# A change to a kernel

A Trainium2 kernel in raw Bass. Each change is traced through the code before it is run; then its result is given, and at the end why.

## The inputs

From the reference program:

~~~python
kernel_name = 'mk_adaln_d2_jaxref_r8_752c05'
~~~

The reference program's inputs, by name, type and shape:

~~~text
L0_attn_x: float32 [8, 512, 128]
L0_attn_in_proj_w: float32 [772, 128]
L0_attn_conv_w: float32 [512, 4]
L0_attn_conv_b: float32 [512]
L0_attn_dt_bias: float32 [4]
L0_attn_A_log: float32 [4]
L0_attn_D: float32 [4]
L0_attn_norm_w: float32 [256]
L0_attn_out_proj_w: float32 [128, 256]
L0_ffn_gate_w: float32 [8, 128]
L0_ffn_W1: float32 [8, 128, 128]
L0_ffn_b1: float32 [8, 128]
L0_ffn_W2: float32 [8, 128, 128]
L0_ffn_b2: float32 [8, 128]
L0_c: float32 [8, 128]
L0_wmod: float32 [128, 768]
L1_attn_Wq: float32 [128, 128]
L1_attn_bq: float32 [128]
L1_attn_Wk: float32 [128, 128]
L1_attn_bk: float32 [128]
L1_attn_Wv: float32 [128, 128]
L1_attn_bv: float32 [128]
L1_attn_Wo: float32 [128, 128]
L1_attn_bo: float32 [128]
L1_ffn_Wr: float32 [8, 128]
L1_ffn_br: float32 [8]
L1_ffn_W1: float32 [8, 512, 128]
L1_ffn_b1: float32 [8, 512]
L1_ffn_W2: float32 [8, 128, 512]
L1_ffn_b2: float32 [8, 128]
L1_ffn_gamma: float32 [128]
L1_ffn_beta: float32 [128]
L1_c: float32 [8, 128]
L1_wmod: float32 [128, 768]
~~~

## The kernel

This version passes the check below. Parts that the changes do not touch are left out, as marked.

~~~python
from contextlib import ExitStack
import concourse.bass as bass
from concourse import mybir
P = 128
F32 = mybir.dt.float32
F32R = mybir.dt.float32r
I32 = mybir.dt.int32
U32 = mybir.dt.uint32
ALU = mybir.AluOpType
ACT = mybir.ActivationFunctionType
AX = mybir.AxisListType
NB = 8
SEQ = 512
NC = SEQ // P
NT = NB * NC
D = 128
DI = 256
NH = 4
HD = DI // NH
NTAP = 4
NE = 8
FF = 512
NG = FF // P
EPS = 1e-5
CAP = int(1.25 * NB * SEQ / NE)
NTOK = NB * SEQ
REGION = NTOK + P
TILES = 2 * NTOK // P + NE
ROW = D + 4
class Chip:
    def __init__(self, nc, a, ctx):
        self.nc, self.a, self.ctx = nc, a, ctx
        self.bank = [ctx.enter_context(nc.psum_tensor(f"bank{i}", [P, 512], F32)) for i in range(8)]
        self.S = {}
        self.base = {}
        self.retired = []
        sb = lambda name, shape, dt=F32: ctx.enter_context(nc.sbuf_tensor(name, shape, dt))
# ... lines 38 to 43 left out
        self.mod = sb("mod", [P, 2, 6, NB])
        self.rows = sb("rows", [P, NB, 6, D])
        self.gate_rows = self.rows[:, :, 3:6, :].rearrange("p b k d -> p k b d")
        self.mod_rows = nc.dram_tensor("mod_rows", (NB, 6 * D), F32).ap()
        self.lg = sb("lg", [P, NT, NE])
# ... lines 49 to 53 left out
        self.queue = nc.dram_tensor("queue", (NE * REGION + NE * P, ROW), F32).ap()
        self.results = nc.dram_tensor("results", (2 * NTOK + 2 * NE * P, D), F32).ap()
# ... lines 56 to 60 left out
        self.br = sb("br", [P, NE])
    def expert_weights(self, ctx):
        sb = lambda name, shape: ctx.enter_context(self.nc.sbuf_tensor(name, shape, F32))
        self.w1 = sb("w1", [P, NE, FF + NG])
        self.w2 = sb("w2", [P, NE, NG, D])
        self.b2 = sb("b2", [P, NE, D])
        self.gamma, self.beta = sb("gamma", [P, D]), sb("beta", [P, D])
        self.gg, self.gb = sb("gg", [P, NB, D]), sb("gb", [P, NB, D])
    def sems(self, names, counting_on=()):
        for n in names:
            self.S[n] = self.ctx.enter_context(self.nc.semaphore(n))
        for n in counting_on:
            old, stands_at = self.retired.pop(0) if self.retired else (None, 0)
            self.S[n] = self.S[old] if old else self.ctx.enter_context(self.nc.semaphore(n))
            self.base[n] = stands_at
    def wait(self, e, name, n):
        if not isinstance(n, int) or n > 0:
            e.wait_ge(self.S[name], n + self.base[name] if name in self.base else n)
    def alone(self, e, s):
        if not isinstance(s, int):
            e.nop(nofuse=True)
def bc3(ap, n, m):
    return ap.rearrange("p (h o) -> p h o", o=1).broadcast_to([P, n, m])
def mixer(nc, k, a):
    x, h_all, ident, mod, lg, bank, S, rows = k.x, k.h_all, k.ident, k.mod, k.lg, k.bank, k.S, k.rows
    half_neg, eps, wait = k.half_neg, k.eps, k.wait
    RES_G, RES_B, GA0, GB0, GA1, GB1 = range(6)
    ROOT_EPS = 16.0 * EPS ** 0.5
    with ExitStack() as ctx:
        def sb(name, shape, dt=F32):
            return ctx.enter_context(nc.sbuf_tensor(name, shape, dt))
# ... lines 92 to 113 left out
        W = 2 * 6 * D
# ... lines 115 to 127 left out
        BEGIN, END = -2 * NC - 2, NT + 4
        chunk = lambda t: 0 <= t < NT
        def slots(body):
            for s in range(BEGIN, END):
                body(s, s // NC, s % NC)
# ... lines 133 to 157 left out
        def hv(ap):
            return ap.rearrange("p (h o) -> p h o", h=NH)
        def over_rows(ap, n):
            return ap.rearrange("p (o d) -> p o d", o=1).broadcast_to([P, n, D])
# ... lines 162 to 200 left out
            def body(s, b, c):
                if s == -7:
                    pool.wait_ge(S["w_in2"], 16 * 6)
                    for i in range(2):
                        ins = g_.tensor_scalar(wo[:, i, :], wo[:, i, :], norm_w[:, i:i + 1], None, ALU.mult)
                    ins.then_inc(S["set_pool"], 1)
                    for i in range(2):
                        ins = g_.tensor_tensor(diag_d[:, i, :], ident[:], d_bc[:, i * P:i * P + P], ALU.mult)
                    ins.then_inc(S["set_diag"], 1)
                t = s - 1
                if chunk(t) and t % NC in (1, 2):
                    wait(pool, "s_state", n_y(t))
                    wait(pool, "o_r", seventh["cum", t // NC] + 1)
                    wait(pool, "s_state", n_y(t))
                    at = (t % NC) * NH
                    g_.tensor_tensor(hv(state_d[:]), hv(state[:]), bc3(ctot[:, (t // NC) % 2, 1, at:at + NH], NH, HD), ALU.mult).then_inc(S["s_sd"], 1)
                if b + 1 < NB and c == 3 and b >= -1:
                    f = b + 1
                    pool.wait_ge(S[f"rows_in{f}"], 16)
                    pool.wait_ge(S["set_pool"], 2)
                    if f >= 2:
                        wait(pool, "o_w", seventh["out", NC * (f - 1) + 1] + 1)
                    g_.tensor_tensor(wo_g[:, f % 2], wo[:], over_rows(rows[:, f, GA0, :], 2), ALU.mult).then_inc(S["s_wog"], 1)
                t = s - 3
                if chunk(t):
                    wait(pool, "l2_ve", t + 1)
                    wait(pool, "l2_xn", t - 1)
                    g_.tensor_tensor(rs2[:, t % 2, :], ve2[:], half_neg[:, 0:1], ALU.pow).then_inc(S["l2_rs"], 1)
                t = s - 1
                if chunk(t):
                    wait(pool, "s_ss", t + 1)
                    wait(pool, "o_x", t - 1)
                    g_.tensor_tensor(rr[:, t % 2, :], ss[:, t % 2, :], half_neg[:, 0:1], ALU.pow).then_inc(S["s_rr"], 1)
                if b >= -1 and b + 1 < NB and c > 0:
                    f = b + 1
                    wait(pool, "l1_xn", f + 1)
                    if c == 1:
                        pool.wait_ge(S[f"rows_in{f}"], 16)
                        wait(pool, "res_x", f)
                        g_.tensor_tensor(rt[:], xn1[:, f % 2], over_rows(rows[:, f, RES_G, :], NC), ALU.mult).then_inc(S["res_1"], 1)
                    elif c == 2:
                        wait(pool, "res_1", f + 1)
                        g_.tensor_tensor(rt[:], rt[:], over_rows(rows[:, f, RES_B, :], NC), ALU.add).then_inc(S["res_2"], 1)
                    else:
                        wait(pool, "res_2", f + 1)
                        g_.tensor_tensor(x[:, f * NC:f * NC + NC, :], x[:, f * NC:f * NC + NC, :], rt[:], ALU.add).then_inc(S["res_x"], 1)
                g = b + 3
                if g < NB and c == 2:
                    wait(pool, "l1_ve", g + 1)
                    wait(pool, "l1_nm", g)
                    wait(pool, "l1_xn", g)
                    g_.tensor_tensor(rs1[:], ve1[:], half_neg[:], ALU.pow).then_inc(S["l1_rs"], 1)
# ... lines 253 to 262 left out
            def z_leaves(f, i):
                n = ring["z", f, i]
                wait(act, "f_mm", n + 1)
                wait(act, "d_raw", f)
                if f == 1:
                    wait(act, "w_mul", NTAP)
                if f >= 2:
                    wait(act, "s_yz", NC * (f - 2) + i + 1)
                ac.activation(dtr[:, i * NH:i * NH + NH], bank[n % 2][:, DI:DI + NH], ACT.Copy)
                ac.activation(zs[:, f % 2, i, :], bank[n % 2][:, 0:DI], ACT.Silu).then_inc(S["f_ev"], 1)
# ... lines 273 to 367 left out
        def _(dve):
            v = nc.vector
            n = [0]
            def step(ins):
                n[0] += 1
                ins.then_inc(S["c_gate"], 1)
                dve.wait_ge(S["c_gate"], n[0])
            def body(s, b, c):
# ... lines 376 to 435 left out
                    v.tensor_tensor(hv(xdt[:, s % 2, :]), hv(bank[2][:, 0:DI]), bc3(dt[:, q, c * NH:c * NH + NH], NH, HD), ALU.mult).then_inc(S["s_xdt"], 1)
# ... lines 437 to 535 left out
                if front and c == 1:
                    wait(dve, "d_ln", f + 1)
                    wait(dve, "s_xdt", NC * (f - 1) if f >= 1 else 0)
                    v.scalar_tensor_tensor(out=dt[:, f % 2, :], in0=dtw[:], scalar=0.0, in1=dtl[:], op0=ALU.max, op1=ALU.add).then_inc(S["d_dt"], 1)
                if chunk(t):
# ... lines 541 to 547 left out
                if chunk(s - 4):
                    wait(dve, "o_r", seventh["out", s] + 1)
                    v.max(mx[:, s % 2, :], lg[:, s - 4, :]).then_inc(S["r_mx"], 1)
                if chunk(t):
                    wait(dve, "l2_ag", t + 1)
# ... lines 553 to 559 left out
                if chunk(s - 4):
                    wait(dve, "r_mx", s - 3)
                    v.max_index(mi[:, s - 4, :], mx[:, s % 2, :], lg[:, s - 4, :]).then_inc(S["r_mi"], 1)
            slots(body)
            dve.wait_ge(S["r_mi"], NT)
# ... lines 565 to 573 left out
            def split3(dst, l_hi, l_lo, r_hi, r_lo, first, last):
                t_.matmul(dst, l_hi, r_hi, start=first, stop=False)
                t_.matmul(dst, l_lo, r_hi, start=False, stop=False)
                return t_.matmul(dst, l_hi, r_lo, start=False, stop=last)
            def z(f, i):
                n = ring["z", f, i]
                wait(pe, "f_ev", n - 1)
                wait(pe, "h_lo", f + 1)
                wait(pe, "w_lo", 1)
                at = slice(3 + i * P, 3 + i * P + P)
                split3(bank[n % 2][:, 0:DI + NH], h_hi[:, f % 2, at], h_lo[:, f % 2, at], wz_hi[:], wz_lo[:], True, True).then_inc(S["f_mm"], 1)
            def conv(f, c, taps):
                n = ring["conv", f, c]
                wait(pe, "f_ev", n - 1)
                wait(pe, "w_lo", NTAP + 1)
                for j in taps:
                    mm = split3(bank[n % 2][:], wc_hi[:, j, c * P:c * P + P], wc_lo[:, j, c * P:c * P + P],
                                h_hi[:, f % 2, j:j + SEQ], h_lo[:, f % 2, j:j + SEQ], j == 0, j == NTAP - 1)
                if taps[-1] == NTAP - 1:
                    mm.then_inc(S["f_mm"], 1)
# ... lines 594 to 707 left out
def l0_experts(nc, k, a):
    x, h_all, ones, lg, ix, bank, S = k.x, k.h_all, k.ones, k.lg, k.ix, k.bank, k.S
    wait, alone = k.wait, k.alone
    k.sems(("g_step", "g_cnt", "g_flag", "g_in", "g_sh", "g_exp", "g_comb", "g_hmm", "g_hev", "g_ymm", "g_acc", "g_gated", "g_x"))
    with ExitStack() as ctx:
        sb = lambda name, shape, dt=F32: ctx.enter_context(nc.sbuf_tensor(name, shape, dt))
# ... lines 714 to 719 left out
        def any_expert_kept(e):
            e.wait_ge(S["g_flag"], 1)
            return e.value_load(flag[0:1, 0:1], min_val=0, max_val=1) != 0
        @block.vector
        def _(dve):
            v = nc.vector
            n = [0]
            def step(ins):
                n[0] += 1
                ins.then_inc(S["g_step"], 1)
                dve.wait_ge(S["g_step"], n[0])
# ... lines 731 to 739 left out
            with dve.If(any_expert_kept(dve)):
                step(v.tensor_reduce(peak[:], lg[:], AX.X, ALU.max))
                v.tensor_tensor(ex[:], lg[:], bc3(peak[:], NT, NE), ALU.subtract).then_inc(S["g_sh"], 1)
                dve.wait_ge(S["g_exp"], 1)
                step(v.tensor_reduce(total[:], ex[:], AX.X, ALU.add))
# ... lines 745 to 767 left out
        def _(sp):
            with sp.If(any_expert_kept(sp)):
                for dst, key in ((w1, "g_w1"), (w2, "g_w2"), (b1, "g_b1"), (b2, "g_b2")):
                    sp.dma_start(dst[:], a[key]).then_inc(S["g_in"], 16)
                sp.wait_ge(S["g_in"], 64)
# ... lines 773 to 776 left out
                def sequence(b):
                    wait(pool, "g_acc", (b + 1) * NE * NC)
                    wait(pool, "g_x", b)
                    alone(pool, b)
                    for c in range(NC):
                        ins = g.tensor_tensor(gated[:, c, :], acc[:, 0, c, :], k.gate_rows[:, 0, b, :], ALU.mult)
                    ins.then_inc(S["g_gated"], 1)
                    wait(pool, "g_gated", b + 1)
                    alone(pool, b)
                    g.tensor_tensor(x[:, bass.ds(b * NC, NC), :], x[:, bass.ds(b * NC, NC), :], gated[:], ALU.add).then_inc(S["g_x"], 1)
# ... lines 787 to 790 left out
        def _(act):
            ac = nc.scalar
            with act.If(any_expert_kept(act)):
                act.wait_ge(S["g_sh"], 1)
                ac.activation(ex[:], ex[:], ACT.Exp).then_inc(S["g_exp"], 1)
                act.wait_ge(S["g_in"], 64)
                def sequence(b):
                    for e in range(NE):
                        wait(act, "g_hmm", b * NE + e + 1)
                        alone(act, b)
                        ac.activation(ht[:, e % 2, :], bank[e % 2][:], ACT.Relu, bias=b1[:, e:e + 1]).then_inc(S["g_hev"], 1)
                sequence(0)
                with act.Fori(1, NB) as b:
# ... lines 804 to 811 left out
                def hidden(b, e):
                    wait(pe, "g_hev", b * NE + e)
                    t_.matmul(bank[e % 2][:], w1[:, e, :], h_all[:, b, :], start=True, stop=True).then_inc(S["g_hmm"], 1)
                def sequence(b):
                    hidden(b, 0)
                    for e in range(NE):
                        wait(pe, "g_hev", b * NE + e + 1)
                        wait(pe, "g_acc", (b * NE + e) * NC)
                        for c in range(NC):
                            y = bank[4 + e % 2][:, c * P:c * P + P]
                            t_.matmul(y, ht[:, e % 2, c * P:c * P + P], w2[:, e, :], start=True, stop=False)
                            mm = t_.matmul(y, ones[0:1, :], b2[:, e, :], start=False, stop=True)
                        mm.then_inc(S["g_ymm"], 1)
                        if e + 1 < NE:
                            hidden(b, e + 1)
# ... lines 827 to 829 left out
def layer1(nc, k, a, out):
    x, h_all, ident, mod, ones, bank, S, w1, w2, b2, gg, gb = k.x, k.h_all, k.ident, k.mod, k.ones, k.bank, k.S, k.w1, k.w2, k.b2, k.gg, k.gb
    wait = k.wait
    UN = 8
    USED = 2 * NTOK // P + NE - 1
    k.sems(("l_in", "q_queued", "a_set", "e_step", "e_tab", "e_out")
           + tuple(f"tile_in{i}" for i in range(UN)) + tuple(f"y_out{i}" for i in range(UN)) + tuple(f"y_in{b}" for b in range(NB)),
           counting_on=("u_mm", "u_act", "u_dve", "v_gate", "a_stats", "a_mv", "a_ve", "a_rs", "a_nm", "a_xn",
            "sc_mm", "sc_max", "sc_exp", "p_t", "p_act", "p_dve", "p_rinv", "pv_mm", "x_new",
            "b_stats", "b_mv", "b_ve", "b_rs", "b_xn", "q_max", "q_at", "q_diff", "q_exp", "q_mask", "q_ms", "q_base",
            "q_rank", "q_mr", "q_pos", "q_wa", "q_w0", "q_w1", "f_cnt",
            "x_t", "x_ev", "w_cp", "h_mm", "ht_a", "ht_d", "y_mm", "y_ev", "y_sc",
            "t_sum", "f_stats", "f_mv", "f_ve", "f_rs", "f_nm", "f_n", "f_x", "f_gg", "f_g", "f_x2"))
    with ExitStack() as ctx:
        sb = lambda name, shape, dt=F32: ctx.enter_context(nc.sbuf_tensor(name, shape, dt))
        wq, wk, wv, wo = (k.attn_w[:, i, :] for i in range(4))
        wvT = sb("wvT", [P, P]); bvT = sb("bvT", [P, P]); wvo = sb("wvo", [P, D]); bvo = sb("bvo", [P, D]); bq = sb("bq", [P, 1])
        wvg = sb("wvg", [P, 2, D]); bvg = sb("bvg", [P, 2, D])
        st_a = sb("st_a", [P, NC, 6]); mv_a = sb("mv_a", [P, NC, 2]); ve_a = sb("ve_a", [P, NC]); rs_a = sb("rs_a", [P, NC]); nm_a = sb("nm_a", [P, NC])
# ... lines 849 to 860 left out
        lg4 = sb("lg4", [P, NC, NE]); top = sb("top", [P, NC, NE]); top_i = sb("top_i", [P, NC, NE], U32)
        ediff = sb("ediff", [P, NC]); eexp = sb("eexp", [P, NC]); wa = sb("wa", [P, NC])
        mk = sb("mk", [P, 2, 2, NC, NE]); ms = sb("ms", [P, NC, NE]); base = sb("base", [P, 2, NC + 1, NE])
        rk = sb("rk", [P, NC, NE]); mr = sb("mr", [P, 2, NC, NE]); pos = sb("pos", [P, NB, 2, NC], I32)
        row = sb("row", [P, NT, 2, ROW])
# ... lines 866 to 874 left out
        groups = [(s, 0, NC) for s in range(5)] + [(s, c, 2) for s in range(5, NB) for c in (0, 2)]
        ends_at = {s * NC + c + n - 1: g for g, (s, c, n) in enumerate(groups)}
        end_of = {g: m for m, g in ends_at.items()}
        groups_upto = lambda s: sum(1 for t, _, _ in groups if t <= s)
        BEGIN, END = -9, NT + 6
        chunk = lambda n: 0 <= n < NT
        seq = lambda s: 0 <= s < NB
        def slots(body):
            for m in range(BEGIN, END):
                body(m, m // NC, m % NC)
        use, acts, dves = {}, [0], [0]
        def used(key, reader):
            count = acts if reader == "u_act" else dves
            count[0] += 1
            use[key] = (len(use), reader, count[0])
        for m in range(BEGIN, END):
            b, c = m // NC, m % NC
            if c == 0 and seq(b + 1):
                used(("v", b + 1), "u_dve")
            if c == 1 and seq(b + 2):
                used(("h3", b + 2), "u_act")
            if c == 2 and seq(b + 2):
                used(("q", b + 2), "u_act")
            if c == 3 and seq(b + 2):
                used(("k", b + 2), "u_act")
            if m - 2 in ends_at:
                used(("h4", ends_at[m - 2]), "u_act")
            if m - 3 in ends_at:
                used(("lg", ends_at[m - 3]), "u_dve")
                used(("row", ends_at[m - 3]), "u_act")
            if m - 4 in ends_at:
                used(("rank", ends_at[m - 4]), "u_dve")
        by_number = {n: (reader, at) for n, reader, at in use.values()}
        bank_of = lambda key: bank[(1, 2, 4)[use[key][0] % 3]]
        def bank_free(pe, key):
            n = use[key][0]
            if n >= 3:
                wait(pe, *by_number[n - 3])
        def filled(e, key):
            wait(e, "u_mm", use[key][0] + 1)
        def read(e, key):
            wait(e, *use[key][1:])
        def over_chunks(ap, n=NC):
            return ap.rearrange("p (o d) -> p o d", o=1).broadcast_to([P, n, ap.shape[-1]])
        def expert(e, t):
            return e.value_load(tile_e[0:1, t:t + 1], min_val=0, max_val=NE - 1)
# ... lines 921 to 927 left out
            def starts_at(t):
                return sp.value_load(tile_at[0:1, t:t + 1], min_val=0, max_val=(NE * REGION + NE * P) - P)
# ... lines 930 to 949 left out
        def _(pool):
# ... lines 951 to 953 left out
            g.tensor_scalar(bq[:], k.attn_b[:, 0:1], 0.125, None, ALU.mult).then_inc(S["a_set"], 1)
            def scatter(q, j):
                s, c0, _ = groups[q]
                if j == 0:
                    wait(pool, "q_pos", q + 1)
                    wait(pool, "q_w1", q + 1)
                    read(pool, ("row", q))
                for i in range(2):
                    pool.indirect_dma_start(k.queue, bass.IndirectOffsetOnAxis(ap=pos[:, s, i, c0 + j:c0 + j + 1], axis=0),
                                            row[:, s * NC + c0 + j, i, :], None).then_inc(S["q_queued"], 16)
            def body(m, b, c):
                if m - 1 in ends_at:
                    q = ends_at[m - 1]
                    n = groups[q][2]
                    wait(pool, "b_ve", q + 1)
                    wait(pool, "b_xn", q)
                    g.tensor_tensor(rs_b[:, 0:n], ve_b[:, 0:n], k.half_neg[:, 0:n], ALU.pow).then_inc(S["b_rs"], 1)
                if c == 3 and seq(b + 3):
                    s = b + 3
                    wait(pool, "a_ve", s + 1)
                    wait(pool, "a_nm", s)
                    wait(pool, "a_xn", s)
                    g.tensor_tensor(rs_a[:], ve_a[:], k.half_neg[:], ALU.pow).then_inc(S["a_rs"], 1)
                for j in range(NC):
                    if m - 5 - j in ends_at and j < groups[ends_at[m - 5 - j]][2]:
                        scatter(ends_at[m - 5 - j], j)
            slots(body)
            for t in range(USED):
                c = t % UN
                wait(pool, "y_sc", t + 1)
                pool.indirect_dma_start(k.results, bass.IndirectOffsetOnAxis(ap=xg[:, c, D:D + 1].bitcast(I32), axis=0),
                                        yw[:, c, :], None).then_inc(S[f"y_out{c}"], 16)
                if t % UN == 1 and t // UN < NB:
                    i = t // UN
                    g.tensor_tensor(gg[:, i, :], k.gamma[:], k.gate_rows[:, 2, i, :], ALU.mult)
                    g.tensor_tensor(gb[:, i, :], k.beta[:], k.gate_rows[:, 2, i, :], ALU.mult).then_inc(S["f_gg"], 1)
                if t % UN == UN // 2 and t // UN < NB:
                    i = t // UN
                    wait(pool, "f_gg", i + 1)
                    g.tensor_tensor(x[:, i * NC:(i + 1) * NC, :], x[:, i * NC:(i + 1) * NC, :], over_chunks(gb[:, i, :]), ALU.add).then_inc(S["f_x"], 1)
            for b in range(NB):
                q = b % 2
# ... lines 996 to 1000 left out
        def _(act):
            ac = nc.scalar
            wait(act, "sc_mm", 2)
            ac.activation(wvT[:], bank[0][:, 0:P], ACT.Copy)
            ac.activation(bvT[:], bank[0][:, P:2 * P], ACT.Copy).then_inc(S["sc_exp"], 1)
            def body(m, b, c):
                n = m + 1
                if chunk(n) and n % 2:
                    wait(act, "p_t", n + 1)
                    wait(act, "pv_mm", n - 1)
                    ac.activation(pt[:, n % 3, :], bank[3][:], ACT.Copy).then_inc(S["p_act"], 1)
                n = m + 3
                if chunk(n):
                    wait(act, "sc_max", n + 1)
                    wait(act, "p_t", n - 2)
                    wait(act, "p_rinv", n - 3)
                    ac.activation(pr[:, n % 3, :], bank[5 + n % 2][:], ACT.Exp, bias=nmx[:, n % 2:n % 2 + 1], accum_out=sm[:, n % 4:n % 4 + 1]).then_inc(S["sc_exp"], 1)
                if c == 0 and seq(b + 2):
                    s = b + 2
                    wait(act, "a_nm", s + 1)
                    if s >= 1:
                        filled(act, ("h3", s - 1))
                    for i in range(NC):
                        ins = ac.activation(xn_a[:, i, :], x[:, s * NC + i, :], ACT.Identity, scale=rs_a[:, i:i + 1], bias=nm_a[:, i:i + 1])
                    ins.then_inc(S["a_xn"], 1)
                if c == 1 and seq(b + 2):
                    s = b + 2
                    filled(act, ("h3", s))
                    if s >= 2:
                        filled(act, ("v", s - 2))
                    ac.activation(h3[:, s % 2, :], bank_of(("h3", s))[:], ACT.Identity, scale=mod[:, 1, 1, s:s + 1], bias=mod[:, 1, 0, s:s + 1]).then_inc(S["u_act"], 1)
                if c == 2 and seq(b + 2):
                    s = b + 2
                    filled(act, ("q", s))
                    wait(act, "sc_mm", 2 + NC * (s - 1))
                    if s == 0:
                        wait(act, "a_set", 1)
                    ac.activation(qT[:, s % 2, :], bank_of(("q", s))[:], ACT.Identity, scale=0.125, bias=bq[:]).then_inc(S["u_act"], 1)
                if c == 3 and seq(b + 2):
                    s = b + 2
                    filled(act, ("k", s))
                    wait(act, "sc_mm", 2 + NC * (s - 1))
                    ac.activation(kT[:, s % 2, :], bank_of(("k", s))[:], ACT.Identity, bias=k.attn_b[:, 1:2]).then_inc(S["u_act"], 1)
                if m - 2 in ends_at:
                    q = ends_at[m - 2]
                    s, _, n = groups[q]
                    filled(act, ("h4", q))
                    if q >= 2:
                        filled(act, ("row", q - 2))
                    ac.activation(h4[:, q % 2, 0:n * P], bank_of(("h4", q))[:, 0:n * P], ACT.Identity, scale=mod[:, 1, 4, s:s + 1], bias=mod[:, 1, 3, s:s + 1]).then_inc(S["u_act"], 1)
                if m - 3 in ends_at:
                    q = ends_at[m - 3]
                    s, c0, n = groups[q]
                    wait(act, "q_diff", q + 1)
                    wait(act, "q_w1", q)
                    ac.activation(eexp[:, 0:n], ediff[:, 0:n], ACT.Exp).then_inc(S["q_exp"], 1)
                    filled(act, ("row", q))
                    src = bank_of(("row", q))[:, 0:n * P].rearrange("p (c d) -> p c d", c=n)
                    ac.activation(row[:, s * NC + c0:s * NC + c0 + n, 0, 0:D], src, ACT.Copy)
                    ac.activation(row[:, s * NC + c0:s * NC + c0 + n, 1, 0:D], src, ACT.Copy).then_inc(S["u_act"], 1)
            slots(body)
            def turn(t):
                wait(act, "x_t", t + 1)
                wait(act, "h_mm", 2 * (t - 1))
                ac.activation(xt[:, t % 2, :], bank[t % 2][:, 0:P], ACT.Copy).then_inc(S["x_ev"], 1)
            def weigh(t):
                c = t % UN
                wait(act, "y_ev", t + 1)
                wait(act, f"y_out{c}", 16 * (t // UN))
                ac.activation(yw[:, c, :], ys[:, c, :], ACT.Copy, scale=xg[:, c, D + 1:D + 2]).then_inc(S["y_sc"], 1)
            turn(0)
            turn(1)
            for t in range(-1, USED):
# ... lines 1074 to 1078 left out
                if t + 1 < USED:
# ... lines 1080 to 1082 left out
                    for g in range(NG // 2):
                        ac.activation(ht[:, p, g * P:g * P + P], bank[2 + p][:, g * P:g * P + P], ACT.Relu,
                                      bias=wc[:, p, FF + g:FF + g + 1]).then_inc(S["ht_a"], 1)
            weigh(USED - 1)
            for b in range(NB):
# ... lines 1088 to 1091 left out
                for c in range(NC):
                    ac.activation(nn[:, q, c, :], bank[b % 4][:, c * P:c * P + P], ACT.Identity,
                                  scale=rs[:, q, c:c + 1], bias=nm[:, q, c:c + 1]).then_inc(S["f_n"], 1)
        @block.vector
        def _(dve):
            v = nc.vector
            n_step = [0]
            def step(ins):
                n_step[0] += 1
                ins.then_inc(S["e_step"], 1)
                dve.wait_ge(S["e_step"], n_step[0])
            v.tensor_copy(row[:, :, :, D:D + 1].bitcast(I32), k.dest[:].rearrange("p t (i o) -> p t i o", o=1))
            def body(m, b, c):
# ... lines 1105 to 1122 left out
                    if s >= 2:
                        read(dve, ("v", s - 2))
                    v.tensor_tensor(wvg[:, s % 2, :], wvo[:], k.gate_rows[:, 1, s, :], ALU.mult)
                    v.tensor_tensor(bvg[:, s % 2, :], bvo[:], k.gate_rows[:, 1, s, :], ALU.mult).then_inc(S["v_gate"], 1)
                n = m + 3
                if chunk(n):
                    wait(dve, "sc_mm", n + 3)
                    wait(dve, "sc_exp", n)
                    v.tensor_reduce(nmx[:, n % 2:n % 2 + 1], bank[5 + n % 2][:], AX.X, ALU.max, negate=True).then_inc(S["sc_max"], 1)
                if m - 5 in ends_at:
                    q = ends_at[m - 5]
                    s, c0, n = groups[q]
                    filled(dve, ("rank", q))
                    v.tensor_tensor(rk[:, 0:n], bank_of(("rank", q))[:, 0:n * NE].rearrange("p (c e) -> p c e", c=n), over_chunks(k.starts[:], n), ALU.add).then_inc(S["u_dve"], 1)
                    read(dve, ("rank", q))
                    for i in range(2):
                        ins = v.tensor_tensor(mr[:, i, 0:n], mk[:, q % 2, i, 0:n], rk[:, 0:n], ALU.mult)
                    ins.then_inc(S["q_mr"], 1)
                n = m
                if chunk(n):
                    wait(dve, "sc_exp", n + 2)
                    wait(dve, "x_new", n - 1)
                    v.reciprocal(rinv[:, n % 2:n % 2 + 1], sm[:, n % 4:n % 4 + 1]).then_inc(S["p_rinv"], 1)
                if m - 5 in ends_at:
                    wait(dve, "q_mr", q + 1)
                    with nc.allow_low_precision(reason="whole numbers below 2 ** 24"):
                        v.tensor_reduce(pos[:, s, :, c0:c0 + groups[q][2]], mr[:, :, 0:groups[q][2]], AX.X, ALU.add).then_inc(S["q_pos"], 1)
                if chunk(n):
                    wait(dve, "p_rinv", n + 1)
                    wait(dve, "pv_mm", n + 2)
                    v.scalar_tensor_tensor(out=x[:, n, :], in0=bank[0][:, 0:D], scalar=rinv[:, n % 2:n % 2 + 1],
                                           in1=x[:, n, :], op0=ALU.mult, op1=ALU.add).then_inc(S["x_new"], 1)
                    wait(dve, "x_new", n + 1)
                    wait(dve, "b_mv", n - 1)
                    v.bn_stats(st_b[:, n % 2, :], x[:, n, :]).then_inc(S["b_stats"], 1)
                if c == 0 and seq(b + 1):
                    s = b + 1
# ... lines 1160 to 1162 left out
                    v.tensor_tensor(vv[:, s % 2], bank_of(("v", s))[:].rearrange("p (c d) -> p c d", c=NC), over_chunks(bvg[:, s % 2, :]),
                                    ALU.add).then_inc(S["u_dve"], 1)
                if chunk(n):
                    s = n // NC
                    wait(dve, "b_stats", n + 1)
                    if s >= 2:
                        wait(dve, "b_xn", groups_upto(s - 2))
                    wait(dve, "b_rs", ends_at[n] if n in ends_at else 0)
                    v.bn_aggr(mv_b[:, s % 2, n % NC, :], st_b[:, n % 2, :]).then_inc(S["b_mv"], 1)
                if m in ends_at:
                    q = ends_at[m]
                    s, c0, n = groups[q]
                    wait(dve, "b_mv", m + 1)
                    v.tensor_scalar(ve_b[:, 0:n], mv_b[:, s % 2, c0:c0 + n].rearrange("p c t -> p (c t)")[:, 1::2], EPS, None, ALU.add).then_inc(S["b_ve"], 1)
                if c == 3 and seq(b + 3):
                    s = b + 3
# ... lines 1179 to 1188 left out
                if m - 1 in ends_at:
                    q = ends_at[m - 1]
                    s, c0, n = groups[q]
                    wait(dve, "b_rs", q + 1)
                    if q >= 1:
                        filled(dve, ("h4", q - 1))
                    for i in range(n):
                        ins = v.tensor_scalar(xn_b[:, i, :], x[:, s * NC + c0 + i, :], mv_b[:, s % 2, c0 + i, 0:1], rs_b[:, i:i + 1], ALU.subtract, ALU.mult)
                    ins.then_inc(S["b_xn"], 1)
                if m - 3 in ends_at:
                    q = ends_at[m - 3]
                    s, c0, n = groups[q]
                    at, done = s * NC + c0, s * NC + c0 + n
                    filled(dve, ("lg", q))
                    v.tensor_tensor(lg4[:, 0:n], bank_of(("lg", q))[:, 0:n * NE].rearrange("p (c e) -> p c e", c=n), over_chunks(k.br[:], n), ALU.add).then_inc(S["u_dve"], 1)
                    read(dve, ("lg", q))
                    for i in range(n):
                        v.max(top[:, i, :], lg4[:, i, :]).then_inc(S["q_max"], 1)
                    wait(dve, "q_max", done)
                    wait(dve, "q_exp", q)
                    v.tensor_tensor(ediff[:, 0:n].rearrange("p (c o) -> p c o", o=1), top[:, 0:n, 1:2], top[:, 0:n, 0:1], ALU.subtract).then_inc(S["q_diff"], 1)
                    for i in range(n):
                        v.max_index(top_i[:, i, :], top[:, i, :], lg4[:, i, :]).then_inc(S["q_at"], 1)
                    wait(dve, "q_at", done)
                    if q >= 2:
                        wait(dve, "q_mr", q - 1)
                    for i in range(2):
                        v.tensor_tensor(mk[:, q % 2, i, 0:n], top_i[:, 0:n, i:i + 1].broadcast_to([P, n, NE]), over_chunks(k.iota[:], n), ALU.is_equal).then_inc(S["q_mask"], 1)
                    wait(dve, "q_mask", 2 * (q + 1))
                    if q >= 1:
                        filled(dve, ("rank", q - 1))
                    v.tensor_tensor(ms[:, 0:n], mk[:, q % 2, 0, 0:n], mk[:, q % 2, 1, 0:n], ALU.add).then_inc(S["q_ms"], 1)
                    wait(dve, "q_ms", q + 1)
                    if q == 0:
                        dve.wait_ge(S["a_set"], 1)
                    for i in range(n):
                        wait(dve, "q_base", at + i)
                        v.tensor_tensor(base[:, q % 2, i + 1, :] if i + 1 < n else base[:, (q + 1) % 2, 0, :], base[:, q % 2, i, :], ms[:, i, :], ALU.add).then_inc(S["q_base"], 1)
                    wait(dve, "q_exp", q + 1)
                    v.tensor_scalar(wa[:, 0:n], eexp[:, 0:n], 1.0, None, ALU.add).then_inc(S["q_wa"], 1)
                    wait(dve, "q_wa", q + 1)
                    v.reciprocal(row[:, at:done, 0, D + 1], wa[:, 0:n]).then_inc(S["q_w0"], 1)
                    wait(dve, "q_w0", q + 1)
                    v.tensor_tensor(row[:, at:done, 1, D + 1], row[:, at:done, 0, D + 1], eexp[:, 0:n], ALU.mult).then_inc(S["q_w1"], 1)
            slots(body)
            tile_rows = k.tile_rows
# ... lines 1235 to 1252 left out
            def bring(t):
                p = t % 2
                e = expert(dve, t)
                wait(dve, "h_mm", 2 * (t - 1))
                wait(dve, "ht_a", (NG // 2) * (t - 1))
                wait(dve, "ht_d", (NG // 2) * (t - 1))
                v.tensor_copy(wc[:, p, :], w1[:, e, :]).then_inc(S["w_cp"], 1)
# ... lines 1260 to 1278 left out
            def stats(b):
                q = b % 2
                wait(dve, "t_sum", b + 1)
                wait(dve, "f_rs", b - 1)
                for c in range(NC):
                    v.bn_stats(st[:, q, c, :], bank[b % 4][:, c * P:c * P + P]).then_inc(S["f_stats"], 1)
                wait(dve, "f_stats", NC * (b + 1))
                for c in range(NC):
                    v.bn_aggr(mv[:, q, c, :], st[:, q, c, :]).then_inc(S["f_mv"], 1)
                wait(dve, "f_mv", NC * (b + 1))
                v.tensor_scalar(ve[:, q, :], mv[:, q].rearrange("p c t -> p (c t)")[:, 1::2], EPS, None, ALU.add).then_inc(S["f_ve"], 1)
            def shift(b):
                q = b % 2
                wait(dve, "f_rs", b + 1)
                wait(dve, "f_mv", NC * (b + 1))
                wait(dve, "f_n", NC * (b - 1))
                v.scalar_tensor_tensor(out=nm[:, q, :], in0=mv[:, q].rearrange("p c t -> p (c t)")[:, 0::2], scalar=-1.0, in1=rs[:, q, :],
                                       op0=ALU.mult, op1=ALU.mult).then_inc(S["f_nm"], 1)
            def join(b):
                q = b % 2
                wait(dve, "f_n", NC * (b + 1))
                wait(dve, "f_gg", NB)
                v.tensor_tensor(ng[:, q], nn[:, q], over_chunks(gg[:, b, :]), ALU.mult).then_inc(S["f_g"], 1)
                wait(dve, "f_g", b + 1)
                wait(dve, "f_x", NB)
                v.tensor_tensor(x[:, b * NC:(b + 1) * NC, :], x[:, b * NC:(b + 1) * NC, :], ng[:, q], ALU.add).then_inc(S["f_x2"], 1)
# ... lines 1305 to 1313 left out
        def _(pe):
# ... lines 1315 to 1317 left out
            def turned(s):
                bank_free(pe, ("h3", s))
                wait(pe, "a_xn", s + 1)
                for i in range(NC):
                    mm = t_.transpose(bank_of(("h3", s))[:, i * P:i * P + P], xn_a[:, i, :], ident[:])
                mm.then_inc(S["u_mm"], 1)
            def query(s):
                bank_free(pe, ("q", s))
                read(pe, ("h3", s))
                t_.matmul(bank_of(("q", s))[:], wq, h3[:, s % 2, :], start=True, stop=True).then_inc(S["u_mm"], 1)
            def key(s):
                bank_free(pe, ("k", s))
                t_.matmul(bank_of(("k", s))[:], wk, h3[:, s % 2, :], start=True, stop=True).then_inc(S["u_mm"], 1)
            def value(s):
                bank_free(pe, ("v", s))
                wait(pe, "v_gate", s + 1)
                for i in range(NC):
                    mm = t_.matmul(bank_of(("v", s))[:, i * P:i * P + P], h3[:, s % 2, i * P:i * P + P], wvg[:, s % 2, :], start=True, stop=True)
                mm.then_inc(S["u_mm"], 1)
            def scores(n):
                s, i = n // NC, n % NC
                wait(pe, "sc_exp", n)
                if i == 0:
                    read(pe, ("q", s))
                    read(pe, ("k", s))
                t_.matmul(bank[5 + n % 2][:], qT[:, s % 2, i * P:i * P + P], kT[:, s % 2, :], start=True, stop=True).then_inc(S["sc_mm"], 1)
            def turn_p(n):
                wait(pe, "sc_exp", n + 2)
                wait(pe, "p_act" if n % 2 else "p_dve", n // 2)
                for i in range(NC):
                    mm = t_.transpose(bank[3 if n % 2 else 7][:, i * P:i * P + P], pr[:, n % 3, i * P:i * P + P], ident[:])
                mm.then_inc(S["p_t"], 1)
            def attend(n):
                s = n // NC
                wait(pe, "p_act" if n % 2 else "p_dve", n // 2 + 1)
                wait(pe, "x_new", n)
                read(pe, ("v", s))
                for i in range(NC):
                    mm = t_.matmul(bank[0][:, 0:D], pt[:, n % 3, i * P:i * P + P], vv[:, s % 2, i, :], start=(i == 0), stop=(i == NC - 1))
                mm.then_inc(S["pv_mm"], 1)
            def hidden_rows(q):
                n = groups[q][2]
                bank_free(pe, ("h4", q))
                wait(pe, "b_xn", q + 1)
                for i in range(n):
                    mm = t_.transpose(bank_of(("h4", q))[:, i * P:i * P + P], xn_b[:, i, :], ident[:])
                mm.then_inc(S["u_mm"], 1)
            def logits(q):
                bank_free(pe, ("lg", q))
                read(pe, ("h4", q))
                for i in range(groups[q][2]):
                    mm = t_.matmul(bank_of(("lg", q))[:, i * NE:i * NE + NE], h4[:, q % 2, i * P:i * P + P], k.wr[:], start=True, stop=True)
                mm.then_inc(S["u_mm"], 1)
            def rows_back(q):
                bank_free(pe, ("row", q))
                for i in range(groups[q][2]):
                    mm = t_.transpose(bank_of(("row", q))[:, i * P:i * P + P], h4[:, q % 2, i * P:i * P + P], ident[:])
                mm.then_inc(S["u_mm"], 1)
            def ranks(q):
                n = groups[q][2]
                bank_free(pe, ("rank", q))
                wait(pe, "q_ms", q + 1)
                to = bank_of(("rank", q))[:, 0:n * NE]
                t_.matmul(to, k.tri[:], ms[:, 0:n].rearrange("p c e -> p (c e)"), start=True, stop=False)
                wait(pe, "q_base", end_of[q])
                t_.matmul(to, ones[:], base[:, q % 2, 0:n].rearrange("p c e -> p (c e)"), start=False, stop=True).then_inc(S["u_mm"], 1)
            wait(pe, "sc_exp", 1)
            t_.matmul(bank[4][:, 0:D], wvT[:], wo, start=True, stop=True)
            t_.matmul(bank[4][:, D:2 * D], bvT[:], wo, start=True, stop=True).then_inc(S["pv_mm"], 1)
            def body(m, b, c):
                if m == BEGIN + 1:
                    wait(pe, "f_cnt", 1)
                if chunk(m + 1):
                    turn_p(m + 1)
                if chunk(m + 3):
                    scores(m + 3)
                if chunk(m):
                    attend(m)
                if c == 0 and seq(b + 1):
                    value(b + 1)
                if c == 1 and seq(b + 2):
                    turned(b + 2)
                if c == 2 and seq(b + 2):
                    query(b + 2)
                if c == 3 and seq(b + 2):
                    key(b + 2)
                if m - 2 in ends_at:
                    hidden_rows(ends_at[m - 2])
                if m - 3 in ends_at:
                    logits(ends_at[m - 3])
                    rows_back(ends_at[m - 3])
                if m - 4 in ends_at:
                    ranks(ends_at[m - 4])
            slots(body)
            wait(pe, "q_base", NT)
            wait(pe, "x_new", NT)
            t_.matmul(bank[0][:, 0:NE], ones[:], base[:, len(groups) % 2, 0, :], start=True, stop=True).then_inc(S["q_rank"], 1)
            pe.wait_ge(S["e_tab"], 1)
            def turn(t):
                c = t % UN
                wait(pe, f"tile_in{c}", 16 * (t // UN + 1))
                wait(pe, "x_ev", t - 1)
                t_.transpose(bank[t % 2][:, 0:P], xg[:, c, 0:D], ident[:]).then_inc(S["x_t"], 1)
            def inner(t):
                p = t % 2
                wait(pe, "x_ev", t + 1)
                wait(pe, "w_cp", t + 1)
                wait(pe, "ht_a", (NG // 2) * (t - 1))
                wait(pe, "ht_d", (NG // 2) * (t - 1))
                for g in range(NG):
                    mm = t_.matmul(bank[(2 if g < NG // 2 else 6) + p][:, g * P:g * P + P], wc[:, p, g * P:g * P + P], xt[:, p, :], start=True, stop=True)
                    if g % 2:
                        mm.then_inc(S["h_mm"], 1)
# ... lines 1431 to 1455 left out
def build_program(nc, a, out):
    with ExitStack() as ctx:
        k = Chip(nc, a, ctx)
        mixer(nc, k, a)
        l0_experts(nc, k, a)
        with ExitStack() as weights:
            k.expert_weights(weights)
            layer1(nc, k, a, out)
def _layouts(i):
# ... lines 1465 to 1480 left out
    return {
# ... lines 1482 to 1489 left out
        "a_log": rep(np.tile(i["L0_attn_A_log"], NC)),
# ... lines 1491 to 1494 left out
        "ident": eye, "ident4": f(np.tile(eye, (1, NC))), "sel": f(sel.reshape(16, 16 * P)), "sel127": sel127,
# ... lines 1496 to 1513 left out
def kernel(**inputs):
# ... lines 1515 to 1520 left out
    for name, v in _layouts({n: _np.asarray(v) for n, v in inputs.items()}).items():
        arrays["in_" + name] = v
        args[name] = nc.dram_tensor("in_" + name, v.shape, _mybir.dt.from_np(v.dtype), kind="ExternalInput").ap()
    out = nc.dram_tensor("out_x", (NB, SEQ, D), F32, kind="ExternalOutput").ap()
# ... lines 1525 to 1528 left out
~~~

## The check

Each version is built for the chip and then run in the instruction-level simulator with its race detector on. The run must end, and the outputs must be finite and agree with the reference within bounds. A version can fail by a data race, a semaphore race, a deadlock, NaN or inf, wrong values, a read of memory that it has not written, or a refusal by the build. The simulator fills memory that was never written with NaN and refuses most reads of bytes that still belong to an earlier tile.

## Change 1, to the kernel above

~~~diff
--- before.py
+++ after.py
@@ -836,7 +836,7 @@
            + tuple(f"tile_in{i}" for i in range(UN)) + tuple(f"y_out{i}" for i in range(UN)) + tuple(f"y_in{b}" for b in range(NB)),
            counting_on=("u_mm", "u_act", "u_dve", "v_gate", "a_stats", "a_mv", "a_ve", "a_rs", "a_nm", "a_xn",
             "sc_mm", "sc_max", "sc_exp", "p_t", "p_act", "p_dve", "p_rinv", "pv_mm", "x_new",
-            "b_stats", "b_mv", "b_ve", "b_rs", "b_xn", "q_max", "q_at", "q_diff", "q_exp", "q_mask", "q_ms", "q_base",
+            "b_stats", "b_mv", "b_ve", "b_rs", "b_xn", "q_max", "q_at", "q_diff", "q_exp", "q_mask", "q_ms", "q_base", "q_lg",
             "q_rank", "q_mr", "q_pos", "q_wa", "q_w0", "q_w1", "f_cnt",
             "x_t", "x_ev", "w_cp", "h_mm", "ht_a", "ht_d", "y_mm", "y_ev", "y_sc",
             "t_sum", "f_stats", "f_mv", "f_ve", "f_rs", "f_nm", "f_n", "f_x", "f_gg", "f_g", "f_x2"))
@@ -882,13 +882,17 @@
         def slots(body):
             for m in range(BEGIN, END):
                 body(m, m // NC, m % NC)
-        use, acts, dves = {}, [0], [0]
+        use, acts, dves, lgs = {}, [0], [0], [0]
         def used(key, reader):
-            count = acts if reader == "u_act" else dves
+            count = acts if reader == "u_act" else dves if reader == "u_dve" else lgs
             count[0] += 1
             use[key] = (len(use), reader, count[0])
         for m in range(BEGIN, END):
             b, c = m // NC, m % NC
+            if m - 4 in ends_at:
+                used(("rank", ends_at[m - 4]), "u_dve")
+            if m - 2 in ends_at:
+                used(("h4", ends_at[m - 2]), "u_act")
             if c == 0 and seq(b + 1):
                 used(("v", b + 1), "u_dve")
             if c == 1 and seq(b + 2):
@@ -898,12 +902,8 @@
             if c == 3 and seq(b + 2):
                 used(("k", b + 2), "u_act")
             if m - 2 in ends_at:
-                used(("h4", ends_at[m - 2]), "u_act")
-            if m - 3 in ends_at:
-                used(("lg", ends_at[m - 3]), "u_dve")
-                used(("row", ends_at[m - 3]), "u_act")
-            if m - 4 in ends_at:
-                used(("rank", ends_at[m - 4]), "u_dve")
+                used(("lg", ends_at[m - 2]), "q_lg")
+                used(("row", ends_at[m - 2]), "u_act")
         by_number = {n: (reader, at) for n, reader, at in use.values()}
         bank_of = lambda key: bank[(1, 2, 4)[use[key][0] % 3]]
         def bank_free(pe, key):
@@ -975,8 +975,8 @@
                     wait(pool, "a_xn", s)
                     g.tensor_tensor(rs_a[:], ve_a[:], k.half_neg[:], ALU.pow).then_inc(S["a_rs"], 1)
                 for j in range(NC):
-                    if m - 5 - j in ends_at and j < groups[ends_at[m - 5 - j]][2]:
-                        scatter(ends_at[m - 5 - j], j)
+                    if m - 4 - j in ends_at and j < groups[ends_at[m - 4 - j]][2]:
+                        scatter(ends_at[m - 4 - j], j)
             slots(body)
             for t in range(USED):
                 c = t % UN
@@ -1009,6 +1009,13 @@
                     wait(act, "p_t", n + 1)
                     wait(act, "pv_mm", n - 1)
                     ac.activation(pt[:, n % 3, :], bank[3][:], ACT.Copy).then_inc(S["p_act"], 1)
+                if m - 2 in ends_at:
+                    q = ends_at[m - 2]
+                    s, _, n = groups[q]
+                    filled(act, ("h4", q))
+                    if q >= 2:
+                        filled(act, ("row", q - 2))
+                    ac.activation(h4[:, q % 2, 0:n * P], bank_of(("h4", q))[:, 0:n * P], ACT.Identity, scale=mod[:, 1, 4, s:s + 1], bias=mod[:, 1, 3, s:s + 1]).then_inc(S["u_act"], 1)
                 n = m + 3
                 if chunk(n):
                     wait(act, "sc_max", n + 1)
@@ -1043,21 +1050,17 @@
                     ac.activation(kT[:, s % 2, :], bank_of(("k", s))[:], ACT.Identity, bias=k.attn_b[:, 1:2]).then_inc(S["u_act"], 1)
                 if m - 2 in ends_at:
                     q = ends_at[m - 2]
-                    s, _, n = groups[q]
-                    filled(act, ("h4", q))
-                    if q >= 2:
-                        filled(act, ("row", q - 2))
-                    ac.activation(h4[:, q % 2, 0:n * P], bank_of(("h4", q))[:, 0:n * P], ACT.Identity, scale=mod[:, 1, 4, s:s + 1], bias=mod[:, 1, 3, s:s + 1]).then_inc(S["u_act"], 1)
-                if m - 3 in ends_at:
-                    q = ends_at[m - 3]
                     s, c0, n = groups[q]
-                    wait(act, "q_diff", q + 1)
-                    wait(act, "q_w1", q)
-                    ac.activation(eexp[:, 0:n], ediff[:, 0:n], ACT.Exp).then_inc(S["q_exp"], 1)
                     filled(act, ("row", q))
                     src = bank_of(("row", q))[:, 0:n * P].rearrange("p (c d) -> p c d", c=n)
                     ac.activation(row[:, s * NC + c0:s * NC + c0 + n, 0, 0:D], src, ACT.Copy)
                     ac.activation(row[:, s * NC + c0:s * NC + c0 + n, 1, 0:D], src, ACT.Copy).then_inc(S["u_act"], 1)
+                if m - 3 in ends_at:
+                    q = ends_at[m - 3]
+                    n = groups[q][2]
+                    wait(act, "q_diff", q + 1)
+                    wait(act, "q_w1", q)
+                    ac.activation(eexp[:, 0:n], ediff[:, 0:n], ACT.Exp).then_inc(S["q_exp"], 1)
             slots(body)
             def turn(t):
                 wait(act, "x_t", t + 1)
@@ -1129,8 +1132,8 @@
                     wait(dve, "sc_mm", n + 3)
                     wait(dve, "sc_exp", n)
                     v.tensor_reduce(nmx[:, n % 2:n % 2 + 1], bank[5 + n % 2][:], AX.X, ALU.max, negate=True).then_inc(S["sc_max"], 1)
-                if m - 5 in ends_at:
-                    q = ends_at[m - 5]
+                if m - 4 in ends_at:
+                    q = ends_at[m - 4]
                     s, c0, n = groups[q]
                     filled(dve, ("rank", q))
                     v.tensor_tensor(rk[:, 0:n], bank_of(("rank", q))[:, 0:n * NE].rearrange("p (c e) -> p c e", c=n), over_chunks(k.starts[:], n), ALU.add).then_inc(S["u_dve"], 1)
@@ -1143,7 +1146,7 @@
                     wait(dve, "sc_exp", n + 2)
                     wait(dve, "x_new", n - 1)
                     v.reciprocal(rinv[:, n % 2:n % 2 + 1], sm[:, n % 4:n % 4 + 1]).then_inc(S["p_rinv"], 1)
-                if m - 5 in ends_at:
+                if m - 4 in ends_at:
                     wait(dve, "q_mr", q + 1)
                     with nc.allow_low_precision(reason="whole numbers below 2 ** 24"):
                         v.tensor_reduce(pos[:, s, :, c0:c0 + groups[q][2]], mr[:, :, 0:groups[q][2]], AX.X, ALU.add).then_inc(S["q_pos"], 1)
@@ -1200,7 +1203,7 @@
                     s, c0, n = groups[q]
                     at, done = s * NC + c0, s * NC + c0 + n
                     filled(dve, ("lg", q))
-                    v.tensor_tensor(lg4[:, 0:n], bank_of(("lg", q))[:, 0:n * NE].rearrange("p (c e) -> p c e", c=n), over_chunks(k.br[:], n), ALU.add).then_inc(S["u_dve"], 1)
+                    v.tensor_tensor(lg4[:, 0:n], bank_of(("lg", q))[:, 0:n * NE].rearrange("p (c e) -> p c e", c=n), over_chunks(k.br[:], n), ALU.add).then_inc(S["q_lg"], 1)
                     read(dve, ("lg", q))
                     for i in range(n):
                         v.max(top[:, i, :], lg4[:, i, :]).then_inc(S["q_max"], 1)
@@ -1389,6 +1392,10 @@
                     wait(pe, "f_cnt", 1)
                 if chunk(m + 1):
                     turn_p(m + 1)
+                if m - 4 in ends_at:
+                    ranks(ends_at[m - 4])
+                if m - 2 in ends_at:
+                    hidden_rows(ends_at[m - 2])
                 if chunk(m + 3):
                     scores(m + 3)
                 if chunk(m):
@@ -1402,12 +1409,8 @@
                 if c == 3 and seq(b + 2):
                     key(b + 2)
                 if m - 2 in ends_at:
-                    hidden_rows(ends_at[m - 2])
-                if m - 3 in ends_at:
-                    logits(ends_at[m - 3])
-                    rows_back(ends_at[m - 3])
-                if m - 4 in ends_at:
-                    ranks(ends_at[m - 4])
+                    logits(ends_at[m - 2])
+                    rows_back(ends_at[m - 2])
             slots(body)
             wait(pe, "q_base", NT)
             wait(pe, "x_new", NT)
~~~

### Trace

1. Hunks in order.
 - The semaphore list gains `q_lg` among the `counting_on` names.
 - `used` gains a third counter, `lgs`. Per slot m the numbering becomes rank(m-4), h4(m-2), v/h3/q/k, lg(m-2), row(m-2), rotating over banks 1, 2, 4.
 - Pool: scatter moves from end+5+j to end+4+j.
 - ACT: h4 moves ahead of the `pr` exp, the row copies move from end+3 to end+2, and eexp stays at end+3.
 - DVE: the two rank blocks (`rk`, `mr`, `pos`) move from end+5 to end+4, and lg4 increments `q_lg`.
 - PE: ranks and hidden_rows go before scores; logits and rows_back go to end+2.

2. Does PE issue order match the numbering? The new `body` runs turn_p, ranks, hidden_rows, scores, attend, value/turned/query/key, logits, rows_back. Of these, the users of banks 1, 2, 4 come as rank, h4, v/h3/q/k, lg, row. Each raises `u_mm` once, so `wait(e, "u_mm", use[key][0] + 1)` names the right fill.

3. Do the reader counts match? On ACT, `u_act` is raised by h4 (top of the slot), then h3/q/k, then row; the numbering is the same. On DVE, `u_dve` is raised by rank at m-4 and by v later in the slot, as numbered. DVE still takes lg at end+3, one slot after its number, so a shared count would have been out of order. The new `q_lg` counts only lg, in q order, and `read(dve, ("lg", q))` waits for q+1 plus its base. `bank_free` takes the reader name from `by_number`, so it waits on `q_lg` too.

4. Is `q_lg` properly created? It comes through `counting_on`, which gives it either a retired semaphore with its base or a fresh one at zero. The insertion shifts the later names by one, but each keeps the base of the semaphore it receives. The retiring code is left out. Printed waits on these names go through `wait`, which adds the base.

5. Slot numbers by hand. Group ends are 3, 7, 11, 15, 19, 21, 23, 25, 27, 29, 31. The first slots are unchanged: -7 h3(0), -6 q0, -5 k0, -4 v0. At m=5, with h4(0)=a: h3(3)=a+1, lg0=a+2, row0=a+3. Then m=6 q3=a+4; m=7 rank0=a+5, k3=a+6; m=8 v3=a+7; m=9 h4(1)=a+8, h3(4)=a+9, lg1=a+10, row1=a+11.

6. Can `bank_free` deadlock here? DVE's `nmx` at slot m waits for scores(m+3), and PE now issues those after ranks and h4 of slot m. So those two must not wait for DVE work of slot m or later. Rank0 (slot 7) frees lg0, read by DVE in slot 6. h4(1) (slot 9) frees rank0, read by DVE in slot 7. h4(0) frees q2, an ACT read. lg1 frees v3, read by DVE in slot 8. row1 frees h4(1), which ACT reads at the top of slot 9, before its exp. No cycle in these trips.

7. Middle change-over. At m=21, z=h4(4), h3(7)=z+1, lg4=z+2, row4=z+3; m=22 q7=z+4. At m=23: rank4=z+5 frees lg4 (DVE slot 22); h4(5)=z+6 frees row4 (ACT slot 21); k7=z+7 frees q7; lg5=z+8 frees rank4, which DVE reads early in slot 23 after `nmx`; PE has issued scores(26) before lg5, so DVE gets there. row5=z+9 frees h4(5). m=24 v7=z+10 frees k7. At m=25: rank5=z+11 frees lg5 (DVE slot 24); h4(6)=z+12 frees row5; lg6=z+13 frees v7; row6=z+14 frees rank5.

8. Tail. At m=27: rank6=z+15 frees h4(6); h4(7)=z+16 frees lg6, read by DVE in slot 26; lg7 frees row6; row7 frees rank6, read early in DVE slot 27. This repeats to m=33; m=35 has rank10 alone, freeing h4(10). END is 38, so the last scatter, slot 31+4+1=36, still runs.

9. Could DVE at end+4 meet a rank not yet possible? `ranks(q)` waits `q_ms` q+1 and `q_base` end_of[q], both raised in DVE slot end+3. For group 0 that is DVE slot 6, PE slot 7, DVE slot 7. turn_p(m+1) ahead of it needs exp(m+1), issued by ACT in slot m-2. Closed.

10. ACT order: h4 at the top waits for hidden_rows of the same PE slot, which needs `b_xn` q+1, raised in DVE slot end+1. The exp after it waits for `sc_max`, which needs only scores behind hidden_rows. The row copies wait on rows_back; logits ahead of it read h4, already issued on ACT. eexp waits on `q_diff` in slot end+3, where DVE reaches lg after its v and rank work; no end is one slot from another, so no row copy stands before it in that slot.

11. Are single buffers overwritten early? `ms` and `base` for q are written after `filled(dve, ("rank", q - 1))`: in the tail DVE slot e+5 against PE slot e+4. `xn_b` waits for h4 of q-1, DVE slot e+3 against PE e+2. `h4[q % 2]` waits for row q-2, which follows logits q-2 on PE; the Trainium skill's TensorE page says matmuls complete in program order. `mk[q % 2]` waits `q_mr` q-1. `eexp` still waits `q_w1`.

12. Names in the DVE body: the second moved block uses `q` and `s` set by the first, and only `n` is reassigned between; it takes `groups[q][2]`. In ACT, `n = m + 3` is reset after the moved h4 block, and the eexp block sets its own `n`. No stale name.

13. Pool: scatter at end+4 waits `q_pos` q+1 (DVE same slot), `q_w1` q+1 (DVE end+3) and `u_act` for row (ACT end+2), covering columns 0:D, D+1 and the index. Does Pool then block `b_rs`? The pow work precedes scatter in each Pool slot, and `q_pos` precedes the `b_rs` wait in DVE's slot. Closed.

14. PSUM sharing: the Trainium skill's PSUM page makes two engines on one bank and quadrant an error, so every reuse needs the reader finished. The n-3 wait supplies that, as traced. The rank pair of matmuls remains adjacent on PE, so no other group clears its bits. After the slots, PE waits `e_tab` and `tile_in`; the lines feeding these are left out.

15. Operands and shapes are unchanged, and no buffer grows. The riskiest new access is h4(7) in slot 27 onto the bank of lg6, ahead of scores; `bank_free` waits `q_lg`, raised one DVE slot earlier. Nothing printed fails, so a pass is forecast, with residual doubt in left-out lines.

Verdict before the run: it passes the check (chance of passing: 87 in 100).

### Result

The version passed the check. It also gave the right result on a Trainium2 chip.

## Why change 1 passed

A near version failed with a data race:

~~~text
RaceCondition: Single-core race (core 0)
READ(lg4) without proper synchronization with prior op WRITE(lg4) which is DVE instruction #1051, but this READ is only synchronized with DVE instructions through #1047.
Prior Instruction I-9781 : DVE TensorTensor wait:S[s_xmm]>=85 out=[dt.float32@lg4_set:[[32, 128], [1, 16]]] in=[dt.float32@bank2_set:[[512, 128], [1, 16]], dt.float32@br_set:[[8, 128], [0, 2], [1, 8]]] op=AluOpType.add  update:S[s_xdt]++1
Current Instruction I-9783 : DVE Max wait:S[s_xdt]>=50 out=[dt.float32@top_set:[[32, 128], [1, 8]]] in=[dt.float32@lg4_set:[[32, 128], [1, 8]]]  update:S[s_xdw]++1
~~~

From that version to this one:

~~~diff
--- before.py
+++ after.py
@@ -837,5 +837,5 @@
            counting_on=("u_mm", "u_act", "u_dve", "v_gate", "a_stats", "a_mv", "a_ve", "a_rs", "a_nm", "a_xn",
             "sc_mm", "sc_max", "sc_exp", "p_t", "p_act", "p_dve", "p_rinv", "pv_mm", "x_new",
-            "b_stats", "b_mv", "b_ve", "b_rs", "b_xn", "q_max", "q_at", "q_diff", "q_exp", "q_mask", "q_ms", "q_base",
+            "b_stats", "b_mv", "b_ve", "b_rs", "b_xn", "q_max", "q_at", "q_diff", "q_exp", "q_mask", "q_ms", "q_base", "q_lg",
             "q_rank", "q_mr", "q_pos", "q_wa", "q_w0", "q_w1", "f_cnt",
             "x_t", "x_ev", "w_cp", "h_mm", "ht_a", "ht_d", "y_mm", "y_ev", "y_sc",
@@ -883,7 +883,7 @@
             for m in range(BEGIN, END):
                 body(m, m // NC, m % NC)
-        use, acts, dves = {}, [0], [0]
+        use, acts, dves, lgs = {}, [0], [0], [0]
         def used(key, reader):
-            count = acts if reader == "u_act" else dves
+            count = acts if reader == "u_act" else dves if reader == "u_dve" else lgs
             count[0] += 1
             use[key] = (len(use), reader, count[0])
@@ -903,5 +903,5 @@
                 used(("k", b + 2), "u_act")
             if m - 2 in ends_at:
-                used(("lg", ends_at[m - 2]), "u_dve")
+                used(("lg", ends_at[m - 2]), "q_lg")
                 used(("row", ends_at[m - 2]), "u_act")
         by_number = {n: (reader, at) for n, reader, at in use.values()}
@@ -1204,5 +1204,5 @@
                     at, done = s * NC + c0, s * NC + c0 + n
                     filled(dve, ("lg", q))
-                    v.tensor_tensor(lg4[:, 0:n], bank_of(("lg", q))[:, 0:n * NE].rearrange("p (c e) -> p c e", c=n), over_chunks(k.br[:], n), ALU.add).then_inc(S["u_dve"], 1)
+                    v.tensor_tensor(lg4[:, 0:n], bank_of(("lg", q))[:, 0:n * NE].rearrange("p (c e) -> p c e", c=n), over_chunks(k.br[:], n), ALU.add).then_inc(S["q_lg"], 1)
                     read(dve, ("lg", q))
                     for i in range(n):
~~~

The easy place to break is the reader count. The change numbers `lg` in slot end+2, but DVE still forms `lg4` in slot end+3, after any `v` work of that slot. `used(("lg", ends_at[m - 2]), "q_lg")` with `.then_inc(S["q_lg"], 1)` keeps this right: only `lg` raises that count, in q order, for both `read` and `bank_free`.

The near version counted `lg` on `u_dve`. Group 5 ends at 21, so lg5 is numbered at m=23 as the 18th `u_dve` use and v7 at m=24 as the 19th. DVE runs v7 first in slot 24, so v7 makes the 18th increment. The wait before `v.max` is then met before the `lg4` write finishes. The message agrees: `s_xdt>=50` is 18 if the reused semaphore stands at 32, `s_xmm>=85` is likewise lg5's fill number 52, plus 1, plus 32, and bank2 is 52 % 3 = 1. The 16-element output is a two-chunk group.

The Trainium skill's VectorE page gives the ground: the DRAIN after each op does not make a same-engine read after write safe, so `v.max` here relied on its wait covering the `lg4` write. Before the change, `lg` was numbered in the slot where DVE ran it, after `v`, so the shared count matched.

The trace in hindsight. The forecast was right. Step 3 decided it: it saw that DVE takes `lg` one slot after its number, that a shared count would be out of order, and that `q_lg` counts `lg` alone. It gave no instance; v7 before lg5 in slot 24 is one. The bank numbering of steps 5, 7 and 8 recounts correctly, with z equal to 44. Step 4 rested on the left-out retiring code and step 14 on the left-out lines feeding its waits. The pass settles those doubts for this version, in the simulator and in the chip run.

To carry over. When a change renumbers uses that share one reader semaphore, compare the numbering order with the order in which that engine raises it; where the two orders differ, a user that runs later than its number can have its wait met by another user's increment, and its own count, or a number in the order in which it runs, is a cure.
